# A change to a kernel

A Trainium2 kernel in raw Bass for eight cores. Each change is traced through the code before it is run; then its result is given, and at the end why.

## The inputs

From the reference program:

~~~python
kernel_name = 'mk_seq_postln_d1_jaxref_2048_dfad7b'
def setup_inputs(seed: int = 0):
    np.random.seed(seed)
    _w = jnp.asarray
    def _L0_attn_setup():
        import jax, jax.numpy as jnp
        import numpy as np
        NUM_HEADS = 16
        NUM_KV_HEADS = 4
        HEAD_DIM = 128
        ROPE_THETA = 10000.0
        def rope_cos_sin(seq_len):
            inv_freq = 1.0 / ROPE_THETA ** (jnp.arange(0, HEAD_DIM, 2, dtype=jnp.float32) / HEAD_DIM)
            t = jnp.arange(seq_len, dtype=jnp.float32)
            freqs = jnp.outer(t, inv_freq)
            return (jnp.cos(freqs), jnp.sin(freqs))
        def apply_rope(x, cos, sin):
            B, H, S, D = x.shape
            xr = x.reshape(B, H, S, D // 2, 2)
            x_real, x_imag = (xr[..., 0], xr[..., 1])
            c = cos[None, None, :, :]
            s = sin[None, None, :, :]
            rot_real = x_real * c - x_imag * s
            rot_imag = x_real * s + x_imag * c
            return jnp.stack([rot_real, rot_imag], axis=-1).reshape(B, H, S, D)
        key = jax.random.key(seed)
        ks = jax.random.split(key, 5)
        H = 2048
        kvd = NUM_KV_HEADS * HEAD_DIM
        sc = 1.0 / np.sqrt(H)
        return {'hidden_states': jax.random.normal(ks[0], (2, 2048, H), dtype=jnp.float32), 'Wq': jax.random.normal(ks[1], (H, H), dtype=jnp.float32) * sc, 'Wk': jax.random.normal(ks[2], (H, kvd), dtype=jnp.float32) * sc, 'Wv': jax.random.normal(ks[3], (H, kvd), dtype=jnp.float32) * sc, 'Wo': jax.random.normal(ks[4], (H, H), dtype=jnp.float32) * sc}
    _L0_attn_in = _L0_attn_setup()
    def _L0_ffn_setup():
        import jax, jax.numpy as jnp
        import numpy as np
        B, S, D = (4, 2048, 2048)
        E, F, K = (8, 1024, 2)
        SF = 1024
        EPS = 1e-06
        def _rmsnorm(x, w, eps=EPS):
            var = jnp.mean(x * x, axis=-1, keepdims=True)
            return x * jax.lax.rsqrt(var + eps) * w
        key = jax.random.key(seed)
        ks = jax.random.split(key, 9)
        g = lambda k, shape, scale: jax.random.normal(k, shape, jnp.float32) * scale
        return {'x': g(ks[0], (B, S, D), 1.0), 'rms_weight': jnp.ones((D,), jnp.float32), 'router_w': g(ks[1], (D, E), 0.02), 'w_gate': g(ks[2], (E, D, F), 0.02), 'w_up': g(ks[3], (E, D, F), 0.02), 'w_down': g(ks[4], (E, F, D), 0.02), 'sw_gate': g(ks[5], (D, SF), 0.02), 'sw_up': g(ks[6], (D, SF), 0.02), 'sw_down': g(ks[7], (SF, D), 0.02)}
    _L0_ffn_in = _L0_ffn_setup()
    _d = {
        "L0_attn_hidden_states": _L0_attn_in["hidden_states"],
        "L0_attn_Wq": _L0_attn_in["Wq"],
        "L0_attn_Wk": _L0_attn_in["Wk"],
        "L0_attn_Wv": _L0_attn_in["Wv"],
        "L0_attn_Wo": _L0_attn_in["Wo"],
        "L0_ffn_rms_weight": _L0_ffn_in["rms_weight"],
        "L0_ffn_router_w": _L0_ffn_in["router_w"],
        "L0_ffn_w_gate": _L0_ffn_in["w_gate"],
        "L0_ffn_w_up": _L0_ffn_in["w_up"],
        "L0_ffn_w_down": _L0_ffn_in["w_down"],
        "L0_ffn_sw_gate": _L0_ffn_in["sw_gate"],
        "L0_ffn_sw_up": _L0_ffn_in["sw_up"],
        "L0_ffn_sw_down": _L0_ffn_in["sw_down"],
    }
    _x0 = _d["L0_attn_hidden_states"]
    _d["L0_attn_hidden_states"] = jax.random.normal(jax.random.fold_in(jax.random.key(seed), 1), (2, 8192, 2048), dtype=_x0.dtype)
    del _x0
    return _d
~~~

## The kernel

This version passes the check below. Parts that the changes do not touch are left out, as marked.

~~~python
import numpy as np
import ml_dtypes
import concourse.bass as bass
import concourse.mybir as mybir
from concourse.bass_utils import run_bass_kernel_spmd
from contextlib import ExitStack
F32 = mybir.dt.float32
BF16 = mybir.dt.bfloat16
U32 = mybir.dt.uint32
AF = mybir.ActivationFunctionType
ALU = mybir.AluOpType
AX = mybir.AxisListType
S, D, HD, NH, NKV = 8192, 2048, 128, 16, 4
KVD = NKV * HD
TME = 2048
NCH = S // 128
NMY = TME // 128
# ... lines 18 to 25 stand in the diff
SBUF_TOP = 229312
SBUF_BYTES = SBUF_TOP
def build_nc():
    nc = bass.Bass("TRN2", target_bir_lowering=False)
    din = {}
    def dI(name, shape, dt=F32):
        din[name] = nc.dram_tensor(name, list(shape), dt, kind="ExternalInput").ap()
        return din[name]
    xT = dI("xT", (16, 128, 8192))
    xmine = dI("xmine", (TME, D))
    wq = dI("wq", (4, 128, 8192))
    wk = dI("wk", (128, 8192)); wv = dI("wv", (128, 8192))
    rope = dI("rope", (16, 128, 1024))
    wo = dI("wo", (NH, 128, D))
    rw = dI("rw", (D,))
# ... lines 41 to 47 stand in the diff
    r_sp = nc.dram_tensor("r_sp", [16, 2048], F32, kind="Internal").ap()
    at_sp = nc.dram_tensor("at_sp", [NH, 128, TME], BF16, kind="Internal").ap()
# ... lines 50 to 57 stand in the diff
        o = (galloc_off[0] + align - 1) // align * align
        galloc_off[0] = o + nb
        return nc.alloc_sbuf_tensor_at(name, list(shape), dt, offset=o)
    cexpb = galloc("cexpb", (128, 1), F32)
    R0 = (galloc_off[0] + 63) // 64 * 64
    p8 = nc.alloc_psum_tensor("p8", [128, 4096], F32)
    bank = [p8[:, i * 512:(i + 1) * 512] for i in range(8)]
    names = ("init ld_wk ld_wv ld_wq0 ld_wq1 ld_wq2 ld_wq3 ld_x0 ld_x1 ld_x2 ld_x3 "
             "ld_tab0 ld_tab1 kq kqfree rm v vfree rope st_q0 st_q1 "
             "ld_qb0 ld_qb1 ld_qb2 sel s ex av avc add strip accm zc1 st_z ld_z zred zrec st_r ld_r nrm "
             "st_a0 st_a1 st_a2 st_a3 "
             "ld_c zt st_zt ld_rt ld_s0 ld_s1 ld_s2 ld_s3 ld_s4 ld_s5 ld_s6 ld_s7 ld_wo pc ld_xr0 ld_xr1 ld_xr2 ld_at0 ld_at1 ld_rwb wo x1p ln sq sq2 x1n h st_x1_0 st_x1_1 st_x1_2 "
# ... lines 70 to 76 stand in the diff
    S_ = {n: stack.enter_context(nc.semaphore(n)) for n in names}
    def at_off(name, shape, dt, off):
        assert off % 64 == 0 and off + {F32: 4, U32: 4, BF16: 2}[dt] * int(np.prod(shape[1:])) <= SBUF_TOP, name
        return nc.alloc_sbuf_tensor_at(name, list(shape), dt, offset=off)
    kt_own = at_off("kt_own", (128, 4 * 2048), BF16, R0)
    v_own = at_off("v_own", (128, 16 * 512), BF16, R0 + 16384)
    BIG = R0 + 32768
# ... lines 84 to 86 left out
    R3 = BIG + 98304
# ... lines 88 to 96 left out
    NB = 8
    qb = [at_off(f"qb{i}", (128, 4 * 512), BF16, R3 + 4096 * i) for i in range(3)]
    o2 = R3 + 12288
# ... lines 100 to 124 left out
    h_t = [at_off(f"h{i}", (128, 2048), BF16, BIG + 36864 + 4096 * i) for i in range(3)]
    rw_b = at_off("rw_b", (128, 2048), F32, BIG + 86016)
    hT = at_off("hT", (128, 2 * 16384), BF16, R3)
    a_sh = at_off("a_sh", (128, NFC * 2048), BF16, R0)
    ring = [at_off(f"ring{i}", (128, 4096), BF16, BIG + 8192 * i) for i in range(12)]
# ... lines 130 to 137 stand in the diff
        o = (small[0] + 63) // 64 * 64
        small[0] = o + {F32: 4, U32: 4, BF16: 2}[dt] * int(np.prod(shape[1:]))
# ... lines 140 to 146 stand in the diff
    l_bn = [tail(f"l_bn{i}", (128, 24), F32) for i in range(2)]
    s_u = [tail(f"s_u{i}", (128, NMY), U32) for i in range(2)]
    widx = tail("widx", (128, NBL * 12), U32)
    r_w1 = tail("r_w1", (128, NMY), F32)
    r_w2 = tail("r_w2", (128, NMY), F32)
# ... lines 152 to 169 stand in the diff
        KQ0.append(KQ0[-1] + (4 if kind == "kv" else 16))
    def x_slot(t):
        return xsl[t] if t < 4 else xsl[t % 2]
# ... lines 173 to 186 left out
    def pe_p1(e):
        nv = 0
        for s, (kind, t) in enumerate(STEPS):
            x = x_slot(t)
            x_loaded(e, t)
            if kind == "kv":
                if s == 0:
                    e.wait_ge(S_["ld_wk"], 16)
                for h in range(4):
                    n = KQ0[s] + h
                    e.wait_ge(S_["kqfree"], max(0, n - 3))
                    for j in range(NJ):
                        ins = e.matmul(bank[n % 4], wk_sb[:, j * 512 + h * 128:j * 512 + (h + 1) * 128],
                                       x[:, j * 512:(j + 1) * 512], start=(j == 0), stop=(j == NJ - 1))
                    ins.then_inc(S_["kq"], 1)
                if s == 0:
                    e.wait_ge(S_["ld_wv"], 16)
                for c in range(4):
                    e.wait_ge(S_["vfree"], max(0, nv - 3))
                    for j in range(NJ):
                        ins = e.matmul(bank[4 + nv % 4], x[:, j * 512 + c * 128:j * 512 + (c + 1) * 128],
                                       wv_sb[:, j * 512:(j + 1) * 512], start=(j == 0), stop=(j == NJ - 1))
                    ins.then_inc(S_["v"], 1)
                    nv += 1
            else:
                for h in range(NH):
# ... lines 213 to 216 left out
                    for j in range(NJ):
                        o = (h // 4) * 8192 + j * 512 + (h % 4) * 128
                        ins = e.matmul(bank[n % 4], wq_sb[:, o:o + 128],
                                       x[:, j * 512:(j + 1) * 512], start=(j == 0), stop=(j == NJ - 1))
                    ins.then_inc(S_["kq"], 1)
    def pe_av(e, n):
        u, i = n // NG, n % NG
        g, eb = u // 16, expS[n % NB]
# ... lines 225 to 227 left out
        for k, kc in enumerate(chunks(i)):
            ins = e.matmul(bank[6], v_of(g, kc), eb[:, k * 512:(k + 1) * 512],
                           start=(kc == 0), stop=(kc == 63))
        ins.then_inc(S_["av"], 1)
    def pe_strips(e, n):
# ... lines 233 to 238 left out
        for m in range(lo, i + 1):
            k = 2 if m < 21 else 0
            st = m - lo
            ins = e.matmul(bank[7][32 * st:32 * st + 32, :], e_bf[:, 32 * (u % 4):32 * (u % 4) + 32],
# ... lines 243 to 245 left out
        ins.then_inc(S_["strip"], 1)
    def pe_acc(e, u):
        e.wait_ge(S_["add"], 21 * (u + 1))
        for k in range(2):
            ins = e.matmul(bank[7][32 * k:32 * k + 32, :], e_f[:, 32 * (u % 4):32 * (u % 4) + 32],
                           acc[u % 2][:, k * 512:(k + 1) * 512], start=False, stop=(u % 4 == 3),
                           tile_position=(0, 32 * k))
        ins.then_inc(S_["accm"], 1)
    def pe_p2(e):
        e.wait_ge(S_["sel"], 4)
        for n in range(NG * UNITS + 2):
            u, i = n // NG, n % NG
            if n < NG * UNITS:
# ... lines 259 to 262 left out
                for k, kc in enumerate(chunks(i)):
                    ins = e.matmul(bank[3 * (n % 2) + k], kt_of(g, kc),
                                   qb[b % 3][:, hh * 512:(hh + 1) * 512],
                                   start=True, stop=True)
                ins.then_inc(S_["s"], 1)
# ... lines 268 to 273 left out
    def pe_wo(e, t, half):
# ... lines 275 to 281 left out
        for n in range(2):
            o = 1024 * half + 512 * n
            for h in range(NH):
                ins = e.matmul(bank[2 * half + n],
                               at_b[p % 2][:, h * 256 + (t % 2) * 128:h * 256 + (t % 2) * 128 + 128],
                               wo_h[h][:, o:o + 512], start=(h == 0), stop=(h == NH - 1))
        ins.then_inc(S_["wo"], 1)
    def pe_tr(e, t):
        e.wait_ge(S_["h"], t + 1)
        for half in range(2):
            e.wait_ge(S_["hT"], max(0, 2 * (t - 1) + half + 1))
            for j in range(8):
                ins = e.transpose(bank[4 + half][:, j * 64:(j + 1) * 64].bitcast(BF16),
                                  h_t[t % 3][:, half * 1024 + j * 128:half * 1024 + (j + 1) * 128],
                                  c_id[:])
            ins.then_inc(S_["tr"], 1)
    def pe_logits(e, t):
        e.wait_ge(S_["hT"], 2 * t + 2)
        o = (t // 8) * 16384 + (t % 8) * 128
        for j in range(NJ):
            ins = e.matmul(bank[7][:, t * 8:(t + 1) * 8], hT[:, o + j * 1024:o + j * 1024 + 128],
                           rtw_b[:, j * 8:(j + 1) * 8], start=(j == 0), stop=(j == NJ - 1))
        ins.then_inc(S_["lg"], 1)
# ... lines 305 to 316 left out
    def pe_gu_shared(e, half, fc):
        n = 8 * half + fc
        if half == 0:
            e.wait_ge(S_[f"ld_s{fc}"], 16)
        w = ring[fc]
        for m in range(2):
            e.wait_ge(S_["sil" if m == 0 else "act"], max(0, 2 * n if m == 0 else n))
            for j in range(NJ):
                for q in range(2):
                    o = half * 16384 + j * 1024 + q * 512
                    ins = e.matmul(bank[2 * m + q], w[:, m * 2048 + j * 128:m * 2048 + (j + 1) * 128],
                                   hT[:, o:o + 512], start=(j == 0), stop=(j == NJ - 1))
            ins.then_inc(S_["gu"], 1)
    def pe_places(e):
        e.wait_ge(S_["mask"], 1)
        e.matmul(bank[6][:, 0:128], c_tri[:], r_m[:], start=True, stop=True)
        e.matmul(bank[6][:, 128:256], c_one[:], r_m[:], start=True, stop=True).then_inc(S_["plc"], 1)
    def pe_p4(e):
        for half in range(2):
            for fc in range(NFC):
                pe_gu_shared(e, half, fc)
                if half == 0 and fc == 0:
                    pe_places(e)
# ... lines 340 to 380 stand in the diff
    def pe_p6(e):
        for t in range(NMY):
            for n in range(4):
                w = piece(e, QF + n)
                if t >= 2:
                    e.wait_ge(S_["sum1"], 2 * (t - 2) + n // 2 + 1)
# ... lines 387 to 394 stand in the diff
                ins.then_inc(S_["sd"], 1)
    def tensor_prog(e):
        pe_p1(e); all_here(e, 1)
# ... lines 398 to 402 left out
    def act_p1(e):
        nv = 0
        for kind, t in STEPS:
            for c in range(4 if kind == "kv" else 0):
# ... lines 407 to 409 left out
                e.copy(v[:].rearrange("p (h x) -> p h x", h=4)[:, :, kc * 128:(kc + 1) * 128],
                       bank[4 + nv % 4].rearrange("p (h x) -> p h x", h=4)).then_inc(S_["vfree"], 1)
                nv += 1
    def act_p2(e):
        for n in range(NG * UNITS):
            w = 512 * len(chunks(n % NG))
            e.wait_ge(S_["s"], n + 1)
            if n >= NB:
                e.wait_ge(S_["strip"], strips_done(n - NB))
                m = n - NB
                e.wait_ge(S_["add"], 21 * (m // NG) + min(m % NG + 1, 21))
            p = 1536 * (n % 2)
            e.activation(expS[n % NB][:, 0:w], p8[:, p:p + w], AF.Exp, bias=-SHIFT,
                         scale=float(HD ** -0.5)).then_inc(S_["ex"], 1)
# ... lines 424 to 445 left out
    def act_p4(e):
        e.wait_ge(S_["rt"], 2)
        e.activation(r_p[:], r_p[:], AF.Exp).then_inc(S_["rexp"], 1)
        for n in range(16):
            for q in range(2):
# ... lines 451 to 470 stand in the diff
            e.activation(l_s[t % 2][:, 0:1], l_s[t % 2][:, 6:7], AF.Sqrt).then_inc(S_["sq2"], 1)
            e.wait_ge(S_["ln2"], LNS2 * (t + 1))
# ... lines 473 to 482 left out
    def dve_p1(e):
        nq = 0
        for s, (kind, t) in enumerate(STEPS):
            cs, sn = tab[s % 2][:, 0:512], tab[s % 2][:, 512:1024]
            e.wait_ge(S_[f"ld_tab{s % 2}"], 16 * (s // 2 + 1))
            for h in range(4 if kind == "kv" else NH):
# ... lines 489 to 492 left out
                e.tensor_tensor(rm1[:], b, cs, ALU.mult).then_inc(S_["rm"], 1)
                e.tensor_tensor(rm2[0:64, :], b[64:128, :], sn[64:128, :], ALU.mult
                                ).then_inc(S_["rm"], 1)
                e.tensor_tensor(rm2[64:128, :], b[0:64, :], sn[0:64, :], ALU.mult).then_inc(S_["kqfree"], 1)
                if kind == "kv":
                    dst = (kt_own[:, h * 2048 + t * 512:h * 2048 + (t + 1) * 512] if t < 4 else
                           kt_rest[:, h * 6144 + (t - 4) * 512:h * 6144 + (t - 3) * 512])
                else:
                    dst = qst[nq % 2][:]
# ... lines 502 to 505 left out
                e.tensor_tensor(dst, rm1[:], rm2[:], ALU.add).then_inc(S_["rope"], 1)
    def dve_zsum(e, b):
        e.wait_ge(S_["accm"], 4 * (b + 1))
        e.wait_ge(S_["st_z"], 16 * b)
        e.tensor_copy(zs[:], bank[7]).then_inc(S_["zc1"], 1)
# ... lines 511 to 530 left out
    def dve_p2(e):
# ... lines 532 to 538 left out
        for u in range(UNITS):
            for i in range(21):
# ... lines 541 to 544 left out
                if i == 0:
                    e.wait_ge(S_["accm"], max(0, u - 1))
                    e.tensor_copy(acc[u % 2][:], expS[n % NB][:, 0:1024]).then_inc(S_["add"], 1)
                else:
                    e.wait_ge(S_["add"], 21 * u + i)
                    e.tensor_tensor(acc[u % 2][:], acc[u % 2][:], expS[n % NB][:, 0:1024], ALU.add
                                    ).then_inc(S_["add"], 1)
# ... lines 552 to 554 left out
            e.tensor_copy(avr[u % 4][:], bank[6]).then_inc(S_["avc"], 1)
        for i in (3, 9, 15):
            dve_tail(e, 15, i)
    def dve_x1(e, t):
# ... lines 559 to 561 left out
        for half in range(2):
            xs = x[:, half * 1024:(half + 1) * 1024]
            e.wait_ge(S_["wo"], 2 * t + half + 1)
            e.tensor_tensor(xs, xs, p8[:, half * 1024:(half + 1) * 1024], ALU.add).then_inc(S_["x1p"], 1)
# ... lines 566 to 573 left out
        e.tensor_scalar(s[:, 6:7], s[:, 5:6], 1e-5, None, ALU.add).then_inc(S_["ln"], 1)
# ... lines 575 to 577 left out
        e.tensor_scalar(s[:, 7:8], s[:, 5:6], s[:, 1:2], 1e-6, ALU.mult, ALU.add).then_inc(S_["ln"], 1)
# ... lines 579 to 581 left out
        e.tensor_scalar(s[:, 3:4], s[:, 4:5], s[:, 0:1], -1.0, ALU.mult, ALU.mult).then_inc(S_["ln"], 1)
    def dve_h(e, t):
# ... lines 584 to 588 left out
        e.scalar_tensor_tensor(h_t[t % 3][:], xr[t % 3][:], l_s[t % 2][:, 1:2], rw_b[:],
                               ALU.mult, ALU.mult).then_inc(S_["h"], 1)
# ... lines 591 to 596 left out
    def t8(ap):
        return ap.rearrange("p (t x) -> p t x", x=8)
    def over8(ap):
        return ap.unsqueeze(2).broadcast_to([128, NMY, 8])
    def overt(ap):
        return ap.unsqueeze(1).broadcast_to([128, NMY, 8])
    def dve_route(e):
# ... lines 604 to 606 left out
        e.tensor_reduce(r_v1[:], t8(lg), AX.X, ALU.max).then_inc(rt, 1)
        e.wait_ge(rt, 1)
        e.tensor_tensor(t8(r_p[:]), t8(lg), over8(r_v1[:]), ALU.subtract).then_inc(rt, 1)
        e.wait_ge(S_["rexp"], 1)
        e.tensor_reduce(r_v2[:], t8(r_p[:]), AX.X, ALU.add).then_inc(rt, 1)
# ... lines 612 to 614 left out
        e.tensor_tensor(t8(r_p[:]), t8(r_p[:]), over8(r_v2[:]), ALU.mult).then_inc(rt, 1)
        e.wait_ge(rt, 5)
        e.tensor_reduce(r_v1[:], t8(r_p[:]), AX.X, ALU.max).then_inc(rt, 1)
        e.wait_ge(rt, 6)
        e.tensor_tensor(t8(r_c[:]), t8(r_p[:]), over8(r_v1[:]), ALU.is_equal).then_inc(rt, 1)
        e.wait_ge(rt, 7)
        e.tensor_tensor(t8(r_c[:]), t8(r_c[:]), overt(c_f[:, 0:8]), ALU.mult).then_inc(rt, 1)
        e.wait_ge(rt, 8)
        e.tensor_reduce(r_x[:], t8(r_c[:]), AX.X, ALU.max).then_inc(rt, 1)
        e.wait_ge(rt, 9)
        e.tensor_tensor(t8(r_o1[:]), t8(r_c[:]), over8(r_x[:]), ALU.is_equal).then_inc(rt, 1)
        e.wait_ge(rt, 10)
        e.scalar_tensor_tensor(r_p[:], r_o1[:], -2.0, r_p[:], ALU.mult, ALU.add).then_inc(rt, 1)
        e.wait_ge(rt, 11)
        e.tensor_reduce(r_v2[:], t8(r_p[:]), AX.X, ALU.max).then_inc(rt, 1)
        e.wait_ge(rt, 12)
        e.tensor_tensor(t8(r_c[:]), t8(r_p[:]), over8(r_v2[:]), ALU.is_equal).then_inc(rt, 1)
        e.wait_ge(rt, 13)
        e.tensor_tensor(t8(r_c[:]), t8(r_c[:]), overt(c_f[:, 0:8]), ALU.mult).then_inc(rt, 1)
        e.wait_ge(rt, 14)
        e.tensor_reduce(r_x[:], t8(r_c[:]), AX.X, ALU.max).then_inc(rt, 1)
        e.wait_ge(rt, 15)
        e.tensor_tensor(t8(r_o2[:]), t8(r_c[:]), over8(r_x[:]), ALU.is_equal).then_inc(rt, 1)
        e.wait_ge(rt, 16)
        e.tensor_tensor(r_m[:], r_o1[:], r_o2[:], ALU.add).then_inc(S_["mask"], 1)
        e.tensor_tensor(r_x[:], r_v1[:], r_v2[:], ALU.add).then_inc(rt, 1)
# ... lines 641 to 643 left out
        e.tensor_tensor(r_w1[:], r_v1[:], r_x[:], ALU.mult).then_inc(rt, 1)
        e.tensor_tensor(r_w2[:], r_v2[:], r_x[:], ALU.mult).then_inc(rt, 1)
    def dve_places(e):
        pt = S_["pt"]
        pre, tot = bank[6][:, 0:128], bank[6][:, 128:256]
        e.memset(r_exc[:, 0:8], 0.0).then_inc(pt, 1)
        e.wait_ge(S_["plc"], 1)
        for t in range(NMY):
            e.wait_ge(pt, t + 1)
# ... lines 653 to 678 stand in the diff
            e.wait_ge(pt, P + 3 * k + 1)
            e.tensor_reduce(sf[:], t8(r_c[:]), AX.X, ALU.add).then_inc(pt, 1)
# ... lines 681 to 695 stand in the diff
                        ).then_inc(S_["widx"], 1)
    def dve_p4(e):
# ... lines 698 to 700 left out
        for n in range(16):
            half, fc = n // 8, n % 8
            e.wait_ge(S_["gu"], 2 * n + 2)
            e.wait_ge(S_["sil"], 2 * n + 2)
            o = fc * 2048 + half * 1024
            e.tensor_tensor(a_sh[:, o:o + 1024], sil[n % 2][:], p8[:, 1024:2048], ALU.mult
                            ).then_inc(S_["act"], 1)
            if n == 0:
# ... lines 709 to 727 stand in the diff
            L = LNS2 * t
            e.wait_ge(S_[f"ld_xo{t % 4}"], 16 * (t // 4 + 1))
            for half in range(2):
# ... lines 731 to 733 left out
                e.tensor_tensor(xs, xs, p8[:, o:o + 1024], ALU.add).then_inc(S_["sum1"], 1)
            for k in range(2):
# ... lines 736 to 738 left out
                e.scalar_tensor_tensor(x[:], yg[2 * (t % 4) + k][:], (r_w1, r_w2)[k][:, t:t + 1], x[:],
                                       ALU.mult, ALU.add).then_inc(S_["sum2"], 1)
# ... lines 741 to 747 left out
            e.tensor_scalar(s[:, 6:7], s[:, 5:6], 1e-5, None, ALU.add).then_inc(S_["ln2"], 1)
# ... lines 749 to 763 left out
        for s, (kind, t) in enumerate(STEPS):
# ... lines 765 to 780 left out
                    in_=q_sp[4 * g:4 * g + 4, :, qt * 512:(qt + 1) * 512].rearrange("h p q -> p h q")
                    ).then_inc(S_[f"ld_qb{b % 3}"], 16)
# ... lines 783 to 791 stand in the diff
            g, qt = b // 4, b % 4
            if 1 <= b <= 13:
# ... lines 794 to 807 left out
            e.dma_start(out=rb[:], in_=r_sp[b].partition_broadcast(128)).then_inc(S_["ld_r"], 16)
            for hh in range(4):
# ... lines 810 to 815 stand in the diff
                sp_at_load(e, 0)
    def sp_xr(e, t):
# ... lines 818 to 834 left out
    def sp_p3(e):
# ... lines 836 to 838 left out
        for t in range(2, NMY):
            sp_xr(e, t)
# ... lines 841 to 854 stand in the diff
        for fc in range(NFC):
            if fc == 4:
# ... lines 857 to 859 left out
            e.dma_start(out=ring[fc][:], in_=we_sp[(96 + fc) * 128:(97 + fc) * 128, :]
                        ).then_inc(S_[f"ld_s{fc}"], 16)
# ... lines 862 to 866 left out
    def sp_p5(e):
        sp_hs(e, 0)
        sp_hs(e, 1)
# ... lines 870 to 879 stand in the diff
        else:
            e.wait_ge(S_[f"st_o{t % 4}"], 16 * (t // 4))
# ... lines 882 to 907 left out
    def pool_w(e, dst, src, name):
        e.dma_start(out=dst.rearrange("p (a n) -> p a n", n=2048),
                    in_=src.rearrange("p (a n) -> p a n", n=2048)).then_inc(S_[name], 16)
# ... lines 911 to 919 left out
            pool_x(e, t)
    def pool_p2(e):
# ... lines 922 to 927 stand in the diff
        for h in range(NH):
            e.dma_start(out=wo_h[h][:], in_=wo[h]).then_inc(S_["ld_wo"], 16)
    def pool_p3(e):
        for t in range(NMY):
# ... lines 932 to 934 left out
            e.wait_ge(S_["h"], t + 1)
            e.dma_start(out=h_sp[t * 128:(t + 1) * 128, :], in_=h_t[t % 3][:]
# ... lines 937 to 943 stand in the diff
                e.indirect_dma_start(out=hs_sp, out_offset=bass.IndirectOffsetOnAxis(
                    ap=s_u[k][:, t:t + 1], axis=0), in_=hrow[t % 8][:], in_offset=None
                    ).then_inc(S_[f"sc{t // 8}"], 16)
    def pool_free(e, q):
# ... lines 948 to 950 left out
        elif q < 20:
            e.wait_ge(S_["gu"], 16 + 2 * (q - 12) + 2)
        else:
            b, i = (q - 20) // 12, (q - 20) % 12
# ... lines 955 to 961 stand in the diff
            e.indirect_dma_start(out=ring[q % 12][:], out_offset=None, in_=we_sp,
                                 in_offset=bass.IndirectOffsetOnAxis(ap=widx[:, q - 8:q - 7], axis=0)
                                 ).then_inc(S_[f"ld_p{q % 12}"], 16)
    def pool_p6(e):
        for n in range(4):
# ... lines 967 to 974 stand in the diff
            for k in range(2):
                e.indirect_dma_start(out=yg[2 * (t % 4) + k][:], out_offset=None, in_=y_sp,
                                     in_offset=bass.IndirectOffsetOnAxis(ap=s_u[k][:, t:t + 1], axis=0)
# ... lines 978 to 993 left out
def kernel(L0_attn_hidden_states, L0_attn_Wq, L0_attn_Wk, L0_attn_Wv, L0_attn_Wo,
# ... lines 995 to 997 left out
        return np.asarray(a, dtype=np.float32)
# ... lines 999 to 1012 left out
        return np.concatenate([f32(experts), f32(shared)[None]], axis=0)
# ... lines 1014 to 1016 left out
    gu = np.concatenate([cols(with_shared(L0_ffn_w_gate, L0_ffn_sw_gate), 128),
                         cols(with_shared(L0_ffn_w_up, L0_ffn_sw_up), 128)], axis=3)
    dn = cols(with_shared(L0_ffn_w_down, L0_ffn_sw_down), 512)
# ... lines 1020 to 1023 left out
    tables = np.concatenate([np.concatenate([cb, cb], 0).reshape(128, 16, 512),
                             np.concatenate([sb, -sb], 0).reshape(128, 16, 512)], axis=2)
    tables = tables.transpose(1, 0, 2).astype(np.float32)
    cst_b = np.concatenate([np.eye(128), np.triu(np.ones((128, 128)), 1), np.ones((128, 128))],
# ... lines 1028 to 1034 stand in the diff
    nc = build_nc()
    in_maps = []
    for c in range(8):
# ... lines 1038 to 1054 left out
~~~

## The check

Each version is built for the chip and then run in the instruction-level simulator with its race detector on. The run must end, and the outputs must be finite and agree with the reference within bounds. A version can fail by a data race, a semaphore race, a deadlock, NaN or inf, wrong values, a read of memory that it has not written, or a refusal by the build. The simulator fills memory that was never written with NaN and refuses most reads of bytes that still belong to an earlier tile.

## Change 1, to the kernel above

~~~diff
--- before.py
+++ after.py
@@ -18,8 +18,12 @@
 NJ = D // 128
 E, F = 8, 1024
 NFC = F // 128
-BT = 512
-NBL = 15
+BLK = [((512 * (i // 2), 512) if i % 2 == 0 else (4096 + 256 * (i // 2), 256)) for i in range(15)]
+NBL = len(BLK)
+NROW = 8 * 512 + 7 * 256
+K0 = [0]
+for _, ntok in BLK:
+    K0.append(K0[-1] + ntok // 32)
 SHIFT = 12.0
 THETA = 10000.0
 SBUF_BASE = 16576
@@ -41,7 +45,7 @@
     rtw = dI("rtw", (128, NJ * E))
     we = dI("we", (108, 128, 4096))
     cst_b = dI("cst_b", (128, 384), BF16)
-    cst_f = dI("cst_f", (128, 35))
+    cst_f = dI("cst_f", (128, 43))
     dout = nc.dram_tensor("out", [TME, D], F32, kind="ExternalOutput").ap()
     q_sp = nc.dram_tensor("q_sp", [NH, 128, TME], BF16, kind="Internal").ap()
     z_sp = nc.dram_tensor("z_sp", [16, 128, 512], F32, kind="Internal").ap()
@@ -50,8 +54,8 @@
     we_sp = nc.dram_tensor("we_sp", [108 * 128, 4096], BF16, kind="Internal").ap()
     x1_sp = nc.dram_tensor("x1_sp", [TME, D], F32, kind="Internal").ap()
     h_sp = nc.dram_tensor("h_sp", [TME, D], BF16, kind="Internal").ap()
-    hs_sp = nc.dram_tensor("hs_sp", [NBL * BT, D], BF16, kind="Internal").ap()
-    y_sp = nc.dram_tensor("y_sp", [NBL * BT, D], BF16, kind="Internal").ap()
+    hs_sp = nc.dram_tensor("hs_sp", [NROW, D], BF16, kind="Internal").ap()
+    y_sp = nc.dram_tensor("y_sp", [NROW, D], BF16, kind="Internal").ap()
     galloc_off = [SBUF_BASE]
     def galloc(name, shape, dt, align=64):
         nb = {F32: 4, BF16: 2}[dt] * int(np.prod(shape[1:]))
@@ -70,7 +74,7 @@
              "st_h0 st_h1 st_h2 tr hT lg rt rexp mask plc pt widx "
              "ld_hr0 ld_hr1 ld_hr2 ld_hr3 ld_hr4 ld_hr5 ld_hr6 ld_hr7 sc0 sc1 "
              "ld_p0 ld_p1 ld_p2 ld_p3 ld_p4 ld_p5 ld_p6 ld_p7 ld_p8 ld_p9 ld_p10 ld_p11 "
-             "gu sil act ld_hs0 ld_hs1 dn evA evD st_y0 st_y1 st_y2 st_y3 "
+             "gu sil act ld_hs hst hse dn evA evD st_y0 st_y1 st_y2 st_y3 st_y4 st_y5 st_y6 st_y7 "
              "ld_xo0 ld_xo1 ld_xo2 ld_xo3 sd sum1 sum2 ld_yg0 ld_yg1 ld_yg2 ld_yg3 ld_yg4 ld_yg5 ld_yg6 "
              "ld_yg7 ln2 out st_o0 st_o1 st_o2 st_o3 bar").split()
     stack = ExitStack()
@@ -130,8 +134,9 @@
     hrow = [at_off(f"hrow{i}", (128, 2048), BF16, BIG + 65536 + 4096 * i) for i in range(8)]
     yg = [at_off(f"yg{i}", (128, 2048), BF16, BIG + 4096 * i) for i in range(8)]
     hs_t = [at_off(f"hs{i}", (128, 8192), BF16, R3 + 16384 * i) for i in range(2)]
-    a_t = [at_off(f"a{i}", (128, NFC * 512), BF16, R3 + 32768 + 8192 * i) for i in range(2)]
-    y_t = [at_off(f"y{i}", (128, 2048), BF16, R3 + 49152 + 4096 * i) for i in range(4)]
+    hs_r = at_off("hs_r", (128, 8192), BF16, R3 + 32768)
+    a_t = at_off("a", (128, NFC * 512), BF16, R3 + 49152)
+    y_t = [at_off(f"y{i}", (128, 512), BF16, R3 + 57344 + 1024 * i) for i in range(8)]
     xo = [at_off(f"xo{i}", (128, 2048), F32, R3 + 8192 * i) for i in range(4)]
     small = [o2 + 2048 + 384 + 8192 + 768]
     def tail(name, shape, dt):
@@ -140,7 +145,7 @@
         return at_off(name, shape, dt, o)
     c_b = tail("c_b", (128, 384), BF16)
     c_id, c_tri, c_one = c_b[:, 0:128], c_b[:, 128:256], c_b[:, 256:384]
-    c_f = tail("c_f", (128, 35), F32)
+    c_f = tail("c_f", (128, 43), F32)
     rtw_b = tail("rtw_b", (128, NJ * E), BF16)
     zt = tail("zt", (128, D), BF16)
     l_s = [tail(f"l_s{i}", (128, 8), F32) for i in range(2)]
@@ -152,18 +157,22 @@
     r_v1 = tail("r_v1", (128, NMY), F32)
     r_v2 = tail("r_v2", (128, NMY), F32)
     r_x = tail("r_x", (128, NMY), F32)
-    r_u = tail("r_u", (128, E), F32)
-    r_end = tail("r_end", (128, E), F32)
+    r_n = {k: tail(f"r_{k}", (128, E), F32) for k in ("a", "odd", "pend", "oend", "slot", "row", "A", "T", "C", "f")}
+    r_x1 = tail("r_x1", (128, 2), F32)
     r_eb = tail("r_eb", (128, NBL), F32)
     r_exc = tail("r_exc", (128, 17 * E), F32)
     r_m = tail("r_m", (128, 128), BF16)
     r_o1 = tail("r_o1", (128, 128), F32)
     r_o2 = tail("r_o2", (128, 128), F32)
     r_p = tail("r_p", (128, 128), F32)
+    assert small[0] <= SBUF_TOP - 2048
+    sil1 = at_off("sil1", (128, 1024), BF16, SBUF_TOP - 2048)
     small[0] = R3 + 65536
     r_c = tail("r_c", (128, 128), F32)
-    sil = [tail(f"sil{i}", (128, 1024), BF16) for i in range(2)] if o2 + 10240 + 384 + 768 - R3 - 65536 > 4700 else [
-        tail("sil0", (128, 1024), BF16), at_off("sil1", (128, 1024), BF16, SBUF_TOP - 2048)]
+    r_e1 = tail("r_e1", (128, E * NBL), F32)
+    r_e2 = r_c[:, 0:E * NBL]
+    sil = [tail("sil0", (128, 1024), BF16), sil1]
+    assert small[0] <= o2 + 2048 + 384 + 8192 + 768
     STEPS = [("kv", t) for t in range(4)] + [("q", t) for t in range(4)] + [("kv", t) for t in range(4, 16)]
     KQ0 = [0]
     for kind, t in STEPS:
@@ -340,41 +349,65 @@
     def piece(e, q):
         e.wait_ge(S_[f"ld_p{q % 12}"], 16 * ((q - 8) // 12 + 1))
         return ring[q % 12]
+    def pe_hs(e, b, fc):
+        nt = BLK[b][1]
+        src = hs_t[1] if b == 0 else hs_r
+        g = 8 * b + fc
+        e.wait_ge(S_["ld_hs"], 16 * (b + 1))
+        if fc >= 4 or b <= 1:
+            e.wait_ge(S_["hse"], max(0, g - 3))
+        if fc < 4 and b >= 2:
+            e.wait_ge(S_["evA"], K0[b - 1] // 2)
+            e.wait_ge(S_["evD"], K0[b - 1] // 2)
+        ps = bank[4 + fc % 4].bitcast(BF16)
+        for jj in range(2):
+            for tt in range(nt // 128):
+                o = tt * 2048 + (2 * fc + jj) * 128
+                ins = e.transpose(ps[:, jj * nt + tt * 128:jj * nt + (tt + 1) * 128], src[:, o:o + 128], c_id)
+        ins.then_inc(S_["hst"], 1)
     def pe_block_gu(e, b):
-        e.wait_ge(S_[f"ld_hs{b % 2}"], 16 * (b // 2 + 1))
+        nt = BLK[b][1]
         for fc in range(NFC):
             n = 8 * b + fc
             w = piece(e, 8 + 12 * b + fc)
+            if fc == 0:
+                e.wait_ge(S_["hse"], 8 * (b + 1))
             for m in range(2):
                 if m == 0:
                     e.wait_ge(S_["sil"], SIL0 + max(0, n - 1))
                 else:
                     e.wait_ge(S_["act"], ACT0 + max(0, n - 1))
                 for j in range(NJ):
-                    ins = e.matmul(bank[2 * m + n % 2],
+                    ins = e.matmul(bank[2 * m + n % 2][:, 0:nt],
                                    w[:, m * 2048 + j * 128:m * 2048 + (j + 1) * 128],
-                                   hs_t[b % 2][:, j * 512:(j + 1) * 512],
+                                   hs_t[b % 2][:, j * nt:(j + 1) * nt],
                                    start=(j == 0), stop=(j == NJ - 1))
                 ins.then_inc(S_["gu"], 1)
+            if b + 1 < NBL:
+                pe_hs(e, b + 1, fc)
     def pe_block_down(e, b):
+        nt = BLK[b][1]
+        if b + 1 < NBL:
+            e.wait_ge(S_["hse"], 8 * (b + 2))
         for n in range(4):
             w = piece(e, 8 + 12 * b + 8 + n)
             parts = (range(0, 7), range(7, 8)) if n == 0 else (range(8),)
             for part in parts:
-                for tt in range(4):
-                    k = 16 * b + 4 * n + tt
+                for tt in range(nt // 128):
+                    k = K0[b] + (nt // 128) * n + tt
                     if part[0] == 0:
                         e.wait_ge(S_["act"], ACT0 + 8 * b + 7)
                         e.wait_ge(S_["evA" if k % 2 == 0 else "evD"], max(0, k // 2 - 1))
                     else:
                         e.wait_ge(S_["act"], ACT0 + 8 * (b + 1))
                     for fc in part:
-                        ins = e.matmul(bank[4 + tt],
-                                       a_t[b % 2][:, fc * 512 + tt * 128:fc * 512 + (tt + 1) * 128],
+                        ins = e.matmul(bank[4 + k % 4], a_t[:, fc * 512 + tt * 128:fc * 512 + (tt + 1) * 128],
                                        w[:, fc * 512:(fc + 1) * 512], start=(fc == 0), stop=(fc == 7))
                     if part[-1] == 7:
                         ins.then_inc(S_["dn"], 1)
     def pe_p5(e):
+        for fc in range(NFC):
+            pe_hs(e, 0, fc)
         for b in range(NBL):
             pe_block_gu(e, b)
             pe_block_down(e, b)
@@ -387,8 +420,8 @@
                 elif t == 0:
                     e.wait_ge(S_["act"], ACT0 + 8 * NBL)
                 else:
-                    e.wait_ge(S_["evA"], 8 * NBL)
-                    e.wait_ge(S_["evD"], 8 * NBL)
+                    e.wait_ge(S_["evA"], K0[NBL] // 2)
+                    e.wait_ge(S_["evD"], K0[NBL] // 2)
                 for fc in range(NFC):
                     ins = e.matmul(bank[4 * (t % 2) + n], a_sh[:, fc * 2048 + t * 128:fc * 2048 + (t + 1) * 128],
                                    w[:, fc * 512:(fc + 1) * 512], start=(fc == 0), stop=(fc == 7))
@@ -451,20 +484,29 @@
                 e.wait_ge(S_["gu"], 2 * n + 1)
                 e.wait_ge(S_["act"], max(0, n - 1))
                 e.activation(sil[n % 2][:, q * 512:(q + 1) * 512], bank[q], AF.Silu).then_inc(S_["sil"], 1)
+    def act_hs(e, b, fc):
+        nt = BLK[b][1]
+        e.wait_ge(S_["hst"], 8 * b + fc + 1)
+        if fc == 0:
+            e.wait_ge(S_["gu"], 16 if b == 0 else 32 + 16 * max(0, b - 1))
+        e.copy(hs_t[b % 2][:, 2 * fc * nt:(2 * fc + 2) * nt], bank[4 + fc % 4].bitcast(BF16)[:, 0:2 * nt]
+               ).then_inc(S_["hse"], 1)
     def act_p5(e):
+        for fc in range(NFC):
+            act_hs(e, 0, fc)
         for b in range(NBL):
+            nt = BLK[b][1]
             for fc in range(NFC):
                 n = 8 * b + fc
                 e.wait_ge(S_["gu"], 32 + 2 * n + 1)
                 e.wait_ge(S_["act"], ACT0 + max(0, n - 1))
-                e.activation(sil[n % 2][:, 0:512], bank[n % 2], AF.Silu).then_inc(S_["sil"], 1)
-            for k in range(16):
-                if k % 2 == 0:
-                    n, tt = k // 4, k % 4
-                    e.wait_ge(S_["dn"], 16 * b + k + 1)
-                    if n == 0:
-                        e.wait_ge(S_[f"st_y{tt}"], 16 * b)
-                    e.copy(y_t[tt][:, n * 512:(n + 1) * 512], bank[4 + tt]).then_inc(S_["evA"], 1)
+                e.activation(sil[n % 2][:, 0:nt], bank[n % 2][:, 0:nt], AF.Silu).then_inc(S_["sil"], 1)
+                if b + 1 < NBL:
+                    act_hs(e, b + 1, fc)
+            for k in range(K0[b], K0[b + 1], 2):
+                e.wait_ge(S_["dn"], k + 1)
+                e.wait_ge(S_[f"st_y{k % 8}"], 16 * (k // 8))
+                e.copy(y_t[k % 8][:], bank[4 + k % 4]).then_inc(S_["evA"], 1)
     def act_p6(e):
         for t in range(NMY):
             e.wait_ge(S_["ln2"], LNS2 * t + 6)
@@ -653,26 +695,61 @@
             e.tensor_tensor(r_exc[:, 8 * t + 8:8 * t + 16], r_exc[:, 8 * t:8 * t + 8],
                             tot[:, 8 * t:8 * t + 8], ALU.add).then_inc(pt, 1)
         n_e = r_exc[:, 128:136]
+        N = r_n
         e.wait_ge(pt, 17)
-        e.tensor_scalar(r_u[:], n_e, 0.0, None, ALU.is_gt).then_inc(pt, 1)
-        for k in range(1, TME // BT):
-            e.wait_ge(pt, 17 + k)
-            e.scalar_tensor_tensor(r_u[:], n_e, float(BT * k), r_u[:], ALU.is_gt, ALU.add).then_inc(pt, 1)
-        P = 17 + TME // BT
+        e.tensor_scalar(N["odd"][:], n_e, 0.0, None, ALU.is_gt).then_inc(pt, 1)
+        e.tensor_scalar(N["a"][:], n_e, 256.0, None, ALU.is_gt).then_inc(pt, 1)
+        for i, k in enumerate((3, 5, 7)):
+            e.wait_ge(pt, 19 + i)
+            e.scalar_tensor_tensor(N["a"][:], n_e, 256.0 * k, N["a"][:], ALU.is_gt, ALU.add).then_inc(pt, 1)
+        for i, k in enumerate((2, 4, 6)):
+            e.wait_ge(pt, 22 + i)
+            e.scalar_tensor_tensor(N["odd"][:], n_e, 256.0 * k, N["odd"][:], ALU.is_gt, ALU.add
+                                   ).then_inc(pt, 1)
+        e.wait_ge(pt, 25)
+        e.tensor_tensor(N["odd"][:], N["odd"][:], N["a"][:], ALU.subtract).then_inc(pt, 1)
+        e.wait_ge(pt, 26)
+        e.tensor_copy(N["pend"][:], N["a"][:]).then_inc(pt, 1)
+        e.tensor_copy(N["oend"][:], N["odd"][:]).then_inc(pt, 1)
+        for x in range(1, 8):
+            e.wait_ge(pt, 26 + 2 * x)
+            e.tensor_tensor(N["pend"][:, x:x + 1], N["pend"][:, x - 1:x], N["a"][:, x:x + 1], ALU.add
+                            ).then_inc(pt, 1)
+            e.tensor_tensor(N["oend"][:, x:x + 1], N["oend"][:, x - 1:x], N["odd"][:, x:x + 1], ALU.add
+                            ).then_inc(pt, 1)
+        P = 42
         e.wait_ge(pt, P)
-        e.tensor_copy(r_end[:], r_u[:]).then_inc(pt, 1)
-        for x in range(1, 8):
-            e.wait_ge(pt, P + x)
-            e.tensor_tensor(r_end[:, x:x + 1], r_end[:, x - 1:x], r_u[:, x:x + 1], ALU.add).then_inc(pt, 1)
-        P += 8
-        e.wait_ge(pt, P)
-        e.tensor_tensor(r_u[:], r_end[:], r_u[:], ALU.subtract).then_inc(pt, 1)
-        e.wait_ge(pt, P + 1)
-        e.tensor_scalar(r_u[:], r_u[:], float(BT), None, ALU.mult).then_inc(pt, 1)
+        e.tensor_scalar(r_x1[:, 0:1], N["pend"][:, 7:8], -8.0, 0.0, ALU.add, ALU.max).then_inc(pt, 1)
+        e.tensor_scalar(r_x1[:, 1:2], N["pend"][:, 7:8], 512.0, -7680.0, ALU.mult, ALU.add).then_inc(pt, 1)
+        e.tensor_tensor(N["A"][:], N["pend"][:], N["a"][:], ALU.subtract).then_inc(pt, 1)
+        e.tensor_tensor(N["slot"][:], N["oend"][:], N["odd"][:], ALU.subtract).then_inc(pt, 1)
+        e.tensor_scalar(N["T"][:], N["a"][:], 512.0, None, ALU.mult).then_inc(pt, 1)
+        e.wait_ge(pt, P + 5)
+        e.tensor_scalar(N["A"][:], N["A"][:], 512.0, None, ALU.mult).then_inc(pt, 1)
+        e.tensor_scalar(r_x1[:, 0:1], r_x1[:, 0:1], 2.0, None, ALU.mult).then_inc(pt, 1)
+        e.wait_ge(pt, P + 7)
+        e.tensor_scalar(N["slot"][:], N["slot"][:], r_x1[:, 0:1], None, ALU.add).then_inc(pt, 1)
+        e.wait_ge(pt, P + 8)
+        e.tensor_scalar(N["f"][:], N["slot"][:], 7.0, None, ALU.is_ge).then_inc(pt, 1)
+        e.tensor_scalar(N["row"][:], N["slot"][:], 256.0, 4096.0, ALU.mult, ALU.add).then_inc(pt, 1)
+        e.tensor_scalar(N["C"][:], N["slot"][:], 256.0, r_x1[:, 1:2], ALU.mult, ALU.add).then_inc(pt, 1)
+        e.wait_ge(pt, P + 11)
+        e.tensor_tensor(N["C"][:], N["C"][:], N["f"][:], ALU.mult).then_inc(pt, 1)
+        e.wait_ge(pt, P + 12)
+        e.tensor_tensor(N["row"][:], N["row"][:], N["C"][:], ALU.add).then_inc(pt, 1)
+        e.wait_ge(pt, P + 13)
+        e.tensor_tensor(N["C"][:], N["row"][:], N["T"][:], ALU.subtract).then_inc(pt, 1)
+        e.wait_ge(pt, P + 14)
+        e.tensor_tensor(N["C"][:], N["C"][:], N["A"][:], ALU.subtract).then_inc(pt, 1)
         e.tensor_tensor(r_p[:], r_exc[:, 0:128], pre, ALU.add).then_inc(pt, 1)
-        e.wait_ge(pt, P + 3)
-        e.tensor_tensor(t8(r_p[:]), t8(r_p[:]), overt(r_u[:]), ALU.add).then_inc(pt, 1)
-        P += 4
+        e.wait_ge(pt, P + 16)
+        e.tensor_tensor(t8(r_c[:]), t8(r_p[:]), overt(N["T"][:]), ALU.is_ge).then_inc(pt, 1)
+        e.wait_ge(pt, P + 17)
+        e.tensor_tensor(t8(r_c[:]), t8(r_c[:]), overt(N["C"][:]), ALU.mult).then_inc(pt, 1)
+        e.tensor_tensor(t8(r_p[:]), t8(r_p[:]), overt(N["A"][:]), ALU.add).then_inc(pt, 1)
+        e.wait_ge(pt, P + 19)
+        e.tensor_tensor(r_p[:], r_p[:], r_c[:], ALU.add).then_inc(pt, 1)
+        P += 20
         for k, (o, sf, su) in enumerate(((r_o1, r_v1, s_u[0]), (r_o2, r_v2, s_u[1]))):
             e.wait_ge(pt, P + 3 * k)
             e.tensor_tensor(r_c[:], o[:], r_p[:], ALU.mult).then_inc(pt, 1)
@@ -681,15 +758,31 @@
             e.wait_ge(pt, P + 3 * k + 2)
             e.tensor_copy(su[:], sf[:]).then_inc(pt, 1)
         P += 6
+        def eb(ap):
+            return ap.rearrange("p (x b) -> p x b", b=NBL)
+        def overb(ap):
+            return ap.unsqueeze(2).broadcast_to([128, E, NBL])
+        first = c_f[:, 20:20 + NBL].unsqueeze(1).broadcast_to([128, E, NBL])
         e.wait_ge(pt, P)
-        e.tensor_scalar(r_eb[:], c_f[:, 20:20 + NBL], r_end[:, 0:1], None, ALU.is_ge).then_inc(pt, 1)
-        for x in range(1, 8):
-            e.wait_ge(pt, P + x)
-            e.scalar_tensor_tensor(r_eb[:], c_f[:, 20:20 + NBL], r_end[:, x:x + 1], r_eb[:],
-                                   ALU.is_ge, ALU.add).then_inc(pt, 1)
+        e.tensor_tensor(N["T"][:], N["T"][:], N["A"][:], ALU.add).then_inc(pt, 1)
+        e.tensor_tensor(eb(r_e1[:]), first, overb(N["A"][:]), ALU.is_ge).then_inc(pt, 1)
+        e.wait_ge(pt, P + 2)
+        e.tensor_tensor(eb(r_e2), first, overb(N["T"][:]), ALU.is_lt).then_inc(pt, 1)
+        e.wait_ge(pt, P + 3)
+        e.tensor_tensor(r_e1[:], r_e1[:], r_e2, ALU.mult).then_inc(pt, 1)
+        e.wait_ge(pt, P + 4)
+        e.tensor_tensor(eb(r_e2), first, overb(N["row"][:]), ALU.is_equal).then_inc(pt, 1)
+        e.wait_ge(pt, P + 5)
+        e.tensor_tensor(eb(r_e2), eb(r_e2), overb(N["odd"][:]), ALU.mult).then_inc(pt, 1)
+        e.wait_ge(pt, P + 6)
+        e.tensor_tensor(r_e1[:], r_e1[:], r_e2, ALU.add).then_inc(pt, 1)
+        e.wait_ge(pt, P + 7)
+        e.tensor_tensor(eb(r_e1[:]), eb(r_e1[:]), overb(c_f[:, 35:43]), ALU.mult).then_inc(pt, 1)
         e.wait_ge(pt, P + 8)
-        e.tensor_scalar(r_eb[:], r_eb[:], 7.0, 1536.0, ALU.min, ALU.mult).then_inc(pt, 1)
+        e.tensor_reduce(r_eb[:], r_e1[:].rearrange("p (x b) -> p b x", b=NBL), AX.X, ALU.add).then_inc(pt, 1)
         e.wait_ge(pt, P + 9)
+        e.tensor_scalar(r_eb[:], r_eb[:], 1536.0, None, ALU.mult).then_inc(pt, 1)
+        e.wait_ge(pt, P + 10)
         e.tensor_tensor(widx[:].rearrange("p (b x) -> p b x", x=12),
                         r_eb[:].unsqueeze(2).broadcast_to([128, NBL, 12]),
                         c_f[:, 8:20].unsqueeze(1).broadcast_to([128, NBL, 12]), ALU.add
@@ -709,19 +802,18 @@
                 dve_places(e)
     def dve_p5(e):
         for b in range(NBL):
-            e.wait_ge(S_["dn"], max(0, 16 * (b - 1)))
+            nt = BLK[b][1]
+            e.wait_ge(S_["dn"], K0[b])
             for fc in range(NFC):
                 n = 8 * b + fc
                 e.wait_ge(S_["gu"], 32 + 2 * n + 2)
                 e.wait_ge(S_["sil"], SIL0 + n + 1)
-                e.tensor_tensor(a_t[b % 2][:, fc * 512:(fc + 1) * 512], sil[n % 2][:, 0:512],
-                                bank[2 + n % 2], ALU.mult).then_inc(S_["act"], 1)
-            for k in range(1, 16, 2):
-                n, tt = k // 4, k % 4
-                e.wait_ge(S_["dn"], 16 * b + k + 1)
-                if n == 0:
-                    e.wait_ge(S_[f"st_y{tt}"], 16 * b)
-                e.tensor_copy(y_t[tt][:, n * 512:(n + 1) * 512], bank[4 + tt]).then_inc(S_["evD"], 1)
+                e.tensor_tensor(a_t[:, fc * 512:fc * 512 + nt], sil[n % 2][:, 0:nt],
+                                bank[2 + n % 2][:, 0:nt], ALU.mult).then_inc(S_["act"], 1)
+            for k in range(K0[b] + 1, K0[b + 1], 2):
+                e.wait_ge(S_["dn"], k + 1)
+                e.wait_ge(S_[f"st_y{k % 8}"], 16 * (k // 8))
+                e.tensor_copy(y_t[k % 8][:], bank[4 + k % 4]).then_inc(S_["evD"], 1)
     def dve_p6(e):
         for t in range(NMY):
             x, s, bn = xo[t % 4], l_s[t % 2], l_bn[t % 2]
@@ -783,9 +875,6 @@
     def sp_p2(e):
         e.dma_start(out=c_b[:], in_=cst_b).then_inc(S_["ld_c"], 16)
         e.dma_start(out=c_f[:], in_=cst_f).then_inc(S_["ld_c"], 16)
-        e.wait_ge(S_["zt"], 1)
-        for i in range(NBL * BT // 128):
-            e.dma_start(out=hs_sp[i * 128:(i + 1) * 128, :], in_=zt[:]).then_inc(S_["st_zt"], 16)
         for b in range(3):
             sp_qb(e, b)
         for b in range(16):
@@ -810,6 +899,9 @@
                 e.wait_ge(S_["nrm"], 4 * b + hh + 1)
                 e.dma_start(out=at_sp[4 * g + hh][:, qt * 512:(qt + 1) * 512],
                             in_=att[hh][:]).then_inc(S_[f"st_a{hh}"], 16)
+            e.wait_ge(S_["zt"], 1)
+            for i in range(4 * b, min(4 * b + 4, NROW // 128)):
+                e.dma_start(out=hs_sp[i * 128:(i + 1) * 128, :], in_=zt[:]).then_inc(S_["st_zt"], 16)
             if b == 12:
                 sp_xr(e, 0)
                 sp_xr(e, 1)
@@ -841,14 +933,19 @@
             if t % 2 == 0 and t < 14:
                 sp_at_load(e, t // 2 + 1)
     def sp_hs(e, b):
+        row, nt = BLK[b]
+        dst = hs_t[1] if b == 0 else hs_r
         if b == 0:
             e.wait_ge(S_["sc0"], 16 * 16)
             e.wait_ge(S_["sc1"], 16 * 16)
             e.wait_ge(S_["gu"], 16)
-        elif b >= 2:
-            e.wait_ge(S_["gu"], 32 + 16 * (b - 1))
-        e.dma_start(out=hs_t[b % 2][:].rearrange("p (j n) -> p j n", n=512),
-                    in_=hs_sp[b * 512:(b + 1) * 512, :], transpose=True).then_inc(S_[f"ld_hs{b % 2}"], 16)
+        elif b == 1:
+            e.wait_ge(S_["gu"], 32)
+        else:
+            e.wait_ge(S_["hst"], 8 * b)
+        e.dma_start(out=dst[:, 0:nt * 16].rearrange("p (t n) -> p t n", n=2048),
+                    in_=hs_sp[row:row + nt, :].rearrange("(t p) n -> p t n", p=128)
+                    ).then_inc(S_["ld_hs"], 16)
     def sp_p4(e):
         e.wait_ge(S_["pc"], 16 * 108)
         e.wait_ge(S_["wo"], 2 * NMY)
@@ -870,10 +967,13 @@
         for b in range(NBL):
             if b + 2 < NBL:
                 sp_hs(e, b + 2)
-            for tt in range(4):
-                e.wait_ge(S_["evA" if tt % 2 == 0 else "evD"], 8 * b + 6 + tt // 2 + 1)
-                r0 = b * 512 + tt * 128
-                e.dma_start(out=y_sp[r0:r0 + 128, :], in_=y_t[tt][:]).then_inc(S_[f"st_y{tt}"], 16)
+            row, nt = BLK[b]
+            for k in range(K0[b], K0[b + 1]):
+                n, tt = (k - K0[b]) // (nt // 128), (k - K0[b]) % (nt // 128)
+                e.wait_ge(S_["evA" if k % 2 == 0 else "evD"], k // 2 + 1)
+                r0 = row + tt * 128
+                e.dma_start(out=y_sp[r0:r0 + 128, n * 512:(n + 1) * 512], in_=y_t[k % 8][:]
+                            ).then_inc(S_[f"st_y{k % 8}"], 16)
     def sp_x1_back(e, t):
         if t < 4:
             e.wait_ge(S_["gu"], 32 + 16 * NBL)
@@ -922,6 +1022,7 @@
         e.memset(zt[:], 0.0).then_inc(S_["zt"], 1)
         e.dma_start(out=rtw_b[:], in_=rtw).then_inc(S_["ld_rt"], 16)
         for m in range(108):
+            e.wait_ge(S_["s"], 9 * m)
             e.dma_start(out=we_sp[m * 128:(m + 1) * 128, :].rearrange("p (a n) -> p a n", n=2048),
                         in_=we[m].rearrange("p (a n) -> p a n", n=2048)).then_inc(S_["pc"], 16)
         e.wait_ge(S_["av"], NG * 48)
@@ -937,7 +1038,7 @@
                         ).then_inc(S_[f"st_h{t % 3}"], 16)
     def pool_p4(e):
         e.wait_ge(S_["widx"], 1)
-        e.wait_ge(S_["st_zt"], 16 * (NBL * BT // 128))
+        e.wait_ge(S_["st_zt"], 16 * (NROW // 128))
         for t in range(NMY):
             e.wait_ge(S_[f"ld_hr{t % 8}"], 16 * (t // 8 + 1))
             for k in range(2):
@@ -955,7 +1056,7 @@
             if i < 8:
                 e.wait_ge(S_["gu"], 32 + 16 * b + 2 * i + 2)
             else:
-                e.wait_ge(S_["dn"], 16 * b + 4 * (i - 8) + 4)
+                e.wait_ge(S_["dn"], K0[b] + (BLK[b][1] // 128) * (i - 7))
     def pool_p5(e):
         for q in range(8, QF):
             pool_free(e, q)
@@ -967,8 +1068,8 @@
             pool_free(e, QF + n)
             e.dma_start(out=ring[(QF + n) % 12][:], in_=we_sp[(104 + n) * 128:(105 + n) * 128, :]
                         ).then_inc(S_[f"ld_p{(QF + n) % 12}"], 16)
-        for tt in range(4):
-            e.wait_ge(S_[f"st_y{tt}"], 16 * NBL)
+        for i in range(8):
+            e.wait_ge(S_[f"st_y{i}"], 16 * (K0[NBL] // 8))
         for t in range(NMY):
             if t >= 4:
                 e.wait_ge(S_["sum2"], 2 * (t - 3))
@@ -1028,7 +1129,8 @@
                            axis=1).astype(ml_dtypes.bfloat16)
     rows = np.arange(128)[:, None]
     cst_f = np.concatenate([np.tile(8 - np.arange(8), (128, 1)), rows + 128 * np.arange(12)[None, :],
-                            np.tile(np.arange(NBL), (128, 1))], axis=1).astype(np.float32)
+                            np.tile([row for row, _ in BLK], (128, 1)), np.tile(np.arange(8), (128, 1))],
+                           axis=1).astype(np.float32)
     def x_tiles(xb):
         return xb.reshape(16, 512, NJ, 128).transpose(0, 3, 2, 1).reshape(16, 128, 8192)
     xts = [x_tiles(x[b]) for b in range(2)]
~~~

### Trace

1. The diff, in order.
- Constants: `BLK` gives 8 blocks of 512 rows and 7 of 256, alternating. `NROW` is 5888. `K0` steps by 16 or 8, so `K0[15]` is 184.
- `cst_f` grows to 43 columns; `hs_sp` and `y_sp` shrink to 5888 rows.
- Semaphores: `ld_hs0` and `ld_hs1` become one `ld_hs`. `hst`, `hse` and `st_y4..7` are new.
- SBUF: `hs_r` at R3+32768, one `a_t` at R3+49152, eight 1024-byte `y_t` at R3+57344, new routing tails, `sil1` at the top.
- PE: `pe_hs` transposes through banks 4 to 7; gate/up and down take `nt`.
- ACT and DVE: `act_hs` copies, new evacuation loops, new placement arithmetic.
- SP and Pool: plain load in `sp_hs`, zero fill moved, stores per k, `e.wait_ge(S_["s"], 9 * m)`.

2. Layout. `y_t` ends at 57344 + 8·1024 = R3+65536, the end of `hT`. `hs_t[1]` is R3+16384 to 32768, inside `hT` half 0. `hs_r`, `a_t` and `y_t` lie in half 1. Load 0 waits `gu` 16, which ends half 0; load 1 waits 32, which ends half 1. `a_t` and `y_t` are first written past 32. The tail totals depend on left-out updates of `o2`; the two new asserts guard the two tail regions, and no sum can be formed here.

3. Are the transposed shapes consistent? A bank as BF16 holds 1024 columns. For nt = 512, `jj*nt + tt*128` ends at 1024; for 256 it ends at 512. The source column `tt*2048 + (2*fc+jj)*128` matches the loaded `(t n)` layout. The copy fills `2*fc*nt` to `(2*fc+2)*nt`, and gate/up reads `j*nt`. Every transposed run is even and aligned, as the Trainium skill's PSUM page requires for 2-byte transposes. The indexing agrees.

4. Can a transpose overwrite a down result? During block b, `pe_hs(b+1, fc)` with fc < 4 and b+1 ≥ 2 waits `evA` and `evD` at `K0[b] // 2`. At b = 1 that is 8 each, all 16 results of block 0. For fc ≥ 4, `hse` ≥ g−3 means copies 0 to g−4 are done, which frees the same bank. In the other direction, `e.wait_ge(S_["hse"], 8 * (b + 2))` stands before down. Both directions are closed.

5. Down banks: k uses `bank[4 + k % 4]`. Even k = 20 needs `evA` 9, meaning evens 0 to 16; odd 21 needs `evD` 9, meaning odds 1 to 17. The last, k = 183, needs `evD` 90, odds up to 179. Each is the user four back. Eight `y_t` slots are used 23 times each, and `16 * (K0[NBL] // 8)` is 368, equal to 16·23.

6. Could the engines wait in a circle? ACT runs silu fc, then `act_hs(b+1, fc)`, whose transpose PE issues after gate/up fc. SP's load b+2 waits `hst` 8(b+2), reached in gate/up of block b, before the down whose stores follow on SP. DVE waits `dn` ≥ `K0[b]` before rewriting `a_t`; PE has issued those downs already. Pool's last new wait is `s` ≥ 963, below the `av` count NG*48 that it awaits next. No cycle appears.

7. Are the `hs_t` halves reused safely? `act_hs(b+1, 0)` waits `gu` 32+16b, when blocks 0 to b−1 have been consumed. For b+1 = 1 the destination `hs_t[1]` was the source of block 0, and `hst` ≥ 9 follows all eight of those transposes. `hs_r` is reloaded only after `hst` 8b, the last read of block b−1.

8. Placement counts: 17, then `odd` 18 and `a` 19, up to 22, 25, 26, 28, and x = 7 gives 42, which is P. The next 20 operations have waits at P+5, +7, +8, +11 to +14, +16, +17 and +19, each at or past the producer's count. The block map then uses P to P+10, also consistent.

9. Are the placed rows right? For n = 600: `a` = 1, `odd` = 2−1 = 1. Position p ≥ 512 gets p + A + (row − T − A), so the remainder starts at `row`. Slot 7 with `pend` 7 gives 4096+1792 + (1792+3584−7680) = 3584, the spare 512-row block. Ceil(n/256) sums to at most 23, exactly the capacity of 16+7. Pairs beyond eight start at row 4096 and move the odd slots by two each. The column sum 8+12+15+8 is 43. This holds.

10. Zero fill: 46 pieces, four per trip, are finished at b = 11, and Pool waits 16·46 before it scatters.

11. The merged semaphore. Can `e.wait_ge(S_["ld_hs"], 16 * (b + 1))` be met by the wrong load? For load b ≥ 2, SP first waits `hst` 8b, and block b−1's transposes come after PE's wait for 16b. So load b−1 is complete, and only one is in flight.

12. Loads 0 and 1 differ. `sp_p5` runs `sp_hs(e, 0)` and then `sp_hs(e, 1)`. Load 0 waits the scatters and `gu` 16. Load 1 waits only `elif b == 1: e.wait_ge(S_["gu"], 32)`. PE's `gu` 32 comes from the shared phase, before `pe_hs(0, 0)` waits on `ld_hs`. Nothing says that load 0 has landed when load 1 is issued.

13. Does SP queue order close this? The Trainium skill's DMA page says that each DMA posts its 16 as separate increments from up to 16 engines, that completion is not FIFO for an issuing engine, and that two DMAs in flight on one semaphore let a threshold pass early. Both loads have 128 partitions outermost, so k = 16. With load 0 at 12 and load 1 at 4, `ld_hs` is 16 and PE transposes a partly filled `hs_t[1]`. The old code had `ld_hs0` and `ld_hs1`. No printed wait separates the pair.

14. Weighing. Arithmetic, banks, slots and progress close. The one open place is block 0's wait for `ld_hs` ≥ 16, which increments of two unordered loads can meet. It is structural, since the happens-before edge is missing even when timing spreads the loads apart. The unordered write of `hs_t[1]` against the transpose is the same fault seen as data, but the ambiguous wait is its source. Tail space rests on left-out lines and does not carry the verdict. The forecast is a semaphore race on `ld_hs`.

Verdict before the run: it fails with a semaphore race (chance of passing: 22 in 100).

### Result

The version failed with a semaphore race.

~~~text
SemaphoreRace: SP (I-41825) increments semaphore 211:ld_hs from 16 to 32 and is not ordered after PE (I-18918)'s wait for it >= 16, which can be met by SP (I-41823) (incremented it to 16) and also by this update: on hardware the wait may pass after either.
~~~

## Trying a fix

Steps 12 and 13 found it. SP I-41823 is load 0, which takes `ld_hs` to 16; I-41825 is load 1, 16 to 32; PE I-18918 is the wait for 16 in `pe_hs(0, 0)`. Load 1 must be ordered after load 0's increments, so its branch needs its own wait for 16.

~~~diff
--- before.py
+++ after.py
@@ -942,4 +942,5 @@
         elif b == 1:
             e.wait_ge(S_["gu"], 32)
+            e.wait_ge(S_["ld_hs"], 16)
         else:
             e.wait_ge(S_["hst"], 8 * b)
~~~

SP issues load 1 only after load 0's 16 increments, so PE's wait for 16 can be met by load 0 alone. Loads from 2 on already follow `hst` at 8b, after PE's wait for load b-1. Load 0 needs nothing that stands behind the new wait on SP, so no circle forms, and no count or space changes. What remains is a second fault behind the first, in the left-out lines, tail space or placement values. Chance of passing: 85 in 100.

The patched version passed the check.

The run confirms that the added wait for 16 before load 1 ends the semaphore race, and the check found no second fault; the patched version was not run on a chip. It cures the fault and gives up the overlap of loads 0 and 1. "Its branch needs its own wait for 16" is too strong: `hst` at 1, after PE's wait, would also do. "The wait for 16 in `pe_hs(0, 0)`": all eight calls for block 0 wait for 16, and the message does not say which.

## Why change 1 failed

The message reports an increment that is not ordered after the wait and can also meet it. The deciding rule is that an increment that a `>=` wait did not count is safe when it is ordered after that wait, or after the increments that the wait counted. Before the change loads 0 and 1 had `ld_hs0` and `ld_hs1`, so neither could fill the other's count. A chip could be harmed: PE could transpose parts of `hs_t[1]` that have not landed.

The trace in hindsight. The cause was the right one. Steps 12 and 13 decided it, and they hold. Step 11 correctly limited the fault to loads 0 and 1.

Step 2 left the tail sum open because `o2` and other offsets are left out. The patched version changes no layout, so its build settles both asserts. Its pass also agrees with steps 3 to 10 in the simulator, and shows nothing about a chip. The partial count of 12 and 4 in step 13 is an illustration, not run.

To carry over. When several DMA loads count on one semaphore and the consumer waits with `wait_ge` for each load's count, as after a change that merges semaphores, check for each load, the first two above all, that its issue is ordered after the consumer's wait on the previous load's count, or after the previous load's own increments.
